# A change to a kernel

A Trainium2 kernel in raw Bass. Each change is traced through the code before it is run; then its result is given, and at the end why.

## The inputs

The reference program's inputs, by name, type and shape:

~~~text
x: float32 [16, 128, 256]
ctx_2048: float32 [16, 128, 256]
L0_attn_norm1_w: float32 [256]
L0_attn_left_W: float32 [256, 256]
L0_attn_left_b: float32 [256]
L0_attn_right_W: float32 [256, 256]
L0_attn_right_b: float32 [256]
L0_attn_conv_w: float32 [4, 256]
L0_attn_conv_b: float32 [256]
L0_attn_ga_W: float32 [256, 256]
L0_attn_ga_b: float32 [256]
L0_attn_gx_W: float32 [256, 256]
L0_attn_gx_b: float32 [256]
L0_attn_a_param: float32 [256]
L0_attn_out_W: float32 [256, 256]
L0_attn_out_b: float32 [256]
L0_attn_norm2_w: float32 [256]
L0_attn_up1_W: float32 [256, 768]
L0_attn_up1_b: float32 [768]
L0_attn_up2_W: float32 [256, 768]
L0_attn_up2_b: float32 [768]
L0_attn_down_W: float32 [768, 256]
L0_attn_down_b: float32 [256]
L0_xattn_ssm_kernel: float32 [16, 256]
L0_xattn_D: float32 [16]
L0_ffn_gate_w: float32 [64, 256]
L0_ffn_w_gate: float32 [64, 256, 176]
L0_ffn_w_up: float32 [64, 256, 176]
L0_ffn_w_down: float32 [64, 176, 256]
L0_ffn_sh_gate: float32 [352, 256]
L0_ffn_sh_up: float32 [352, 256]
L0_ffn_sh_down: float32 [256, 352]
~~~

## The kernel

This version passes the check below. Parts that the changes do not touch are left out, as marked.

~~~python
from contextlib import ExitStack
import concourse.bass as bass
from concourse import mybir
F32 = mybir.dt.float32
I32 = mybir.dt.int32
ALU = mybir.AluOpType
ACT = mybir.ActivationFunctionType
AX = mybir.AxisListType
P = 128
B, S, D = 16, 128, 256
T = B * S
C = D // P
G = 4
NB = B // G
TG = NB * S
# ... lines 16 to 18 left out
HEADS = S // HD
# ... lines 20 to 22 left out
E, FE, CAP, TOPK = 64, 176, 64, 6
FH = FE // 2
FS = 352
FSC = [128, 128, 96]
EP = E // 2
# ... lines 28 to 38 stand in the diff
                  ("ga_b", C), ("gx_b", C), ("a_param", C), ("up1_b", FJ), ("up2_b", FJ)):
    COLS[_name] = sum(n for _, n in COLS.values()), _n
NCOLS = sum(n for _, n in COLS.values())
DOFF = [sum(HD - k for k in range(d)) for d in range(HD)]
class Steps:
    def __init__(self, sem, per):
        self.sem, self.per = sem, per
    def begin(self, g):
        self.base, self.n = self.per * g, 0
    def did(self, ins):
        ins.then_inc(self.sem, 1)
        self.n += 1
        return self.base + self.n
# ... lines 52 to 55 left out
def build(nc, x, ctx_in, cols_in, outb_in, downb_in, d_in, kpad_in, wlr_in, wg_in, wo_in, wup_in, wdn_in,
          wgate_in, wsh_in, wshd_in, wgu_in, wd_in, out):
    v = Shared()
    v.x, v.ctx_in, v.cols_in, v.outb_in, v.downb_in, v.d_in, v.kpad_in, v.wlr_in, v.wg_in = \
# ... lines 60 to 68 stand in the diff
        def sem(name):
            return stack.enter_context(nc.semaphore(name))
        v.cols = sb("cols", [P, NCOLS])
        v.outb, v.downb = sb("outb", [P, D]), sb("downb", [P, D])
# ... lines 73 to 85 stand in the diff
        v.x3T = sb("x3T", [P, C, TG])
        v.votes = sb("votes", [P, NB, E])
        v.cand = sb("cand", [E, CAP + TG])
        v.sgl = sb("sgl", [P, 2, TG])
        v.shh = sb("shh", [P, len(FSC), TG])
# ... lines 91 to 98 stand in the diff
        def take(n, region=None):
            v = (region or wregion)[:, at[0]:at[0] + n]
            at[0] += n
            return v
        v.wlr = take(C * 2 * D).rearrange("p (c n) -> p c n", c=C)
        v.wg = take(C * 2 * D).rearrange("p (c n) -> p c n", c=C)
        v.wo = take(C * D).rearrange("p (c n) -> p c n", c=C)
        v.wup = take(C * 2 * F).rearrange("p (c n) -> p c n", c=C)
        v.wdn = take(FJ * D).rearrange("p (c n) -> p c n", c=FJ)
        v.toep = take(HEADS * 2 * P).rearrange("p (h n) -> p h n", h=HEADS)
        def expert_weights(n, region):
            wgu = [take(2 * C * 2 * FE, region).rearrange("p (e c n) -> p e c n", e=2, c=C) for _ in range(n)]
            wd = [take(2 * 2 * D, region).rearrange("p (e f n) -> p e f n", e=2, f=2) for _ in range(n)]
            return list(zip(wgu, wd))
        at[0] = 0
        w_ring = expert_weights(4, wregion)
        v.he = take(2 * FE).rearrange("p (k n) -> p k n", k=2)
# ... lines 116 to 122 stand in the diff
        v.xn = take(NB * D, hregion).rearrange("p (b n) -> p b n", b=NB)
        v.xT = take(C * TG, hregion).rearrange("p (c n) -> p c n", c=C)
        v.left = take(C * TG, hregion).rearrange("p (c n) -> p c n", c=C)
        rt = take(C * NB * (S + 3), hregion)
        v.rtv = rt.rearrange("p (c b n) -> p c b n", c=C, b=NB)
        v.hs = take(C * TG, hregion).rearrange("p (c n) -> p c n", c=C)
        v.cv = take(C * TG, hregion).rearrange("p (c n) -> p c n", c=C)
        v.mlp = take(FJ * TG, hregion).rearrange("p (c n) -> p c n", c=FJ)
        v.ri = v.mlp[:, 0:4, :]
        v.th = v.mlp[:, 4:6, :]
        v.xo = take(NB * D, hregion).rearrange("p (b n) -> p b n", b=NB)
        v.xs = take(NB * D, hregion).rearrange("p (b n) -> p b n", b=NB)
        v.gl = take(2 * TG, hregion).rearrange("p (k n) -> p k n", k=2)
        at[0] = 0
# ... lines 137 to 142 stand in the diff
        v.kv = take(2 * C * 4 * PW, cregion).rearrange("p (k c h n) -> p k c h n", k=2, c=C, h=4)
        v.ycv = take(C * HEADS * PW, cregion).rearrange("p (c h n) -> p c h n", c=C, h=HEADS)
        v.q = take(C * HEADS * HD * NB, cregion).rearrange("p (c h n) -> p c h n", c=C, h=HEADS)
        v.acc = take(C * HEADS * HD * NB, cregion).rearrange("p (c h n) -> p c h n", c=C, h=HEADS)
        v.tmp = take(2 * C * HEADS * (HD - 1) * NB, cregion).rearrange("p (t c h n) -> p t c h n", t=2, c=C, h=HEADS)
        at[0] = 0
# ... lines 149 to 154 stand in the diff
        v.rows = sb("rows", [P, NB, ROW])
        v.logit = sb("logit", [P, NB, E])
# ... lines 157 to 168 stand in the diff
        v.tb = [stack.enter_context(nc.psum_tensor(f"tb{k}", [P, 512], F32)) for k in range(2)]
        v.mb = [stack.enter_context(nc.psum_tensor(f"mb{k}", [P, 512], F32)) for k in range(4)]
        v.kb = [stack.enter_context(nc.psum_tensor(f"kb{k}", [P, 512], F32)) for k in range(2)]
        names = """consts_in weights_in x_in ctx_in_s idn tables lru_s d_done tnum_s shw_in zero_out
            kv_ready conv_done conv_evac
            ss1_s rms1_s inv1_s xn_s x_tr xT_s lr_done left_s right_s cvs gates_done gate_s act_a th_s dve_h
# ... lines 175 to 182 stand in the diff
            sync_program(nc, block, v)
            pool_program(nc, block, v)
            act_program(nc, block, v)
# ... lines 186 to 191 left out
def wait(e, sem, value):
    if not (isinstance(value, int) and value <= 0):
        e.wait_ge(sem, value)
def wait_apart(e, v, sem, value):
    if not isinstance(value, int):
        value = e.to_reg(value)
        e.wait_ge(v.s["consts_s"], 1)
    e.wait_ge(sem, value)
# ... lines 200 to 205 left out
def sync_program(nc, block, v):
    s = v.s
    @block.sync
    def _(e):
        def load_x(g):
# ... lines 211 to 214 left out
            e.dma_start(v.xin, v.x[bass.ds(g * NB, NB), :, :].rearrange("b s d -> s b d")).then_inc(s["x_in"], 16)
        def load_ctx(g):
            if not (isinstance(g, int) and g == 0):
                wait_apart(e, v, s["kv_ready"], 4 * g)
            e.dma_start(v.ctxT[:], v.ctx_in[bass.ds(g, 1)].rearrange("o p c n -> (o p) c n")).then_inc(s["ctx_in_s"], 16)
        load_x(0)
        for dst, src in ((v.cols[:], v.cols_in), (v.outb[:], v.outb_in.to_broadcast((P, D))),
                         (v.downb[:], v.downb_in.to_broadcast((P, D))), (v.d_sb[:], v.d_in.to_broadcast((P, HEADS)))):
# ... lines 223 to 225 left out
        e.dma_start(v.krep_dram.rearrange("h (m n) -> h m n", n=KW), v.kpad_in[:, None, :].to_broadcast((HEADS, P, KW)))\
            .then_inc(s["krep_out"], 16)
        load_ctx(0)
        for dst, src in ((v.wgate[:], v.wgate_in), (v.wsh[:], v.wsh_in), (v.wshd[:], v.wshd_in)):
            e.dma_start(dst, src).then_inc(s["shw_in"], 16)
        e.wait_ge(s["krep_out"], 16)
# ... lines 232 to 241 stand in the diff
        def load_pair(p, place, name):
            e.dma_start(place[0], v.wgu_in[p:p + 1].rearrange("o p e c n -> (o p) e c n")).then_inc(s[name], 16)
            e.dma_start(place[1][0:FH], v.wd_in[p:p + 1].rearrange("o p e f n -> (o p) e f n")).then_inc(s[name], 16)
        load_pair(0, v.ring[0], "wring0")
        e.wait_ge(s["x2_s"], 4 * G)
        for p in range(1, 5):
            load_pair(p, v.ring[p], f"wring{p}")
        e.wait_ge(s["conv_done"], HEADS * G)
        for p in range(5, 9):
            load_pair(p, v.ring[p], f"wring{p}")
        e.wait_ge(s["o_tr"], 2 * G)
        for p in range(9, WRING):
            load_pair(p, v.ring[p], f"wring{p}")
        for p in range(WRING, EP):
            e.wait_ge(s["dn_done"], p - WRING + 1)
            load_pair(p, v.ring[p % WRING], f"wring{p % WRING}")
# ... lines 258 to 282 stand in the diff
def pool_program(nc, block, v):
    s = v.s
    psteps = Steps(s["qpool"], QSTEPS)
    @block.gpsimd
    def _(e):
        e.memset(v.zeros[:], 0.0).then_inc(s["idn"], 1)
        e.memset(v.ident[:], 0.0).then_inc(s["idn"], 1)
        e.wait_ge(s["idn"], 2)
# ... lines 291 to 300 stand in the diff
        dtmp = v.ycv[:, 0, :, 0:P]
        e.tensor_tensor(dtmp, v.ident[:, None, :].to_broadcast((P, HEADS, P)),
                        v.d_sb[:, :, None].to_broadcast((P, HEADS, P)), ALU.mult).then_inc(s["d_done"], 1)
        e.wait_ge(s["d_done"], 1)
        e.tensor_tensor(v.toep[:, :, 0:P], v.toep[:, :, 0:P], dtmp, ALU.add).then_inc(s["d_done"], 1)
# ... lines 306 to 314 left out
        def step(gh, gt, gs):
# ... lines 316 to 331 left out
            if gh is not None:
# ... lines 333 to 336 left out
                e.tensor_tensor(v.xs, v.xs, v.xo, ALU.add).then_inc(s["xs_s"], 1)
            if gt is not None:
# ... lines 339 to 341 left out
                for f in query_products(e, v, psteps, slice(HEADS_DVE, HEADS)):
# ... lines 343 to 345 left out
                store_sums(gs)
            if gt is not None:
                wait(e, s["rows_s"], gt + 1)
# ... lines 349 to 379 stand in the diff
            if i >= LAG:
                scatter(i - LAG)
def act_program(nc, block, v):
    s = v.s
    mb, kb = v.mb, v.kb
    @block.scalar
    def _(e):
        def softplus():
# ... lines 388 to 392 left out
            e.activation(v.lru[:, 0], v.lru[:, 0], ACT.Exp, scale=-1.0).then_inc(s["lru_s"], 1)
            e.wait_ge(s["lru_s"], 2)
            e.wait_ge(s["consts_s"], 1)
            e.activation(v.lru[:, 0], v.lru[:, 0], ACT.Ln, bias=v.one[:]).then_inc(s["lru_s"], 1)
            e.activation(v.lru[:, 2], ap, ACT.Relu).then_inc(s["lru_s"], 1)
        def silu_shared(g, f):
            n, bank = FSC[f], (mb[0], mb[2], kb[0])[f]
# ... lines 400 to 402 left out
            e.activation(v.sgl[0:n, f % 2, :], bank[0:n, :], ACT.Silu).then_inc(s["shg_s"], 1)
        def step(gh, gt, gs):
# ... lines 405 to 413 left out
            if head:
# ... lines 415 to 419 left out
                if not tail:
                    e.wait_ge(s["consts_s"], 1)
                e.activation(v.rms1, v.ss1, ACT.Sqrt, scale=1.0 / D, bias=v.eps_rms[:]).then_inc(s["rms1_s"], 1)
                if not tail:
                    softplus()
            if tail:
                wait(e, s["lnA_s"], gt + 1)
                e.activation(v.sdA, v.mv[:, 0, :, 1], ACT.Sqrt, bias=v.eps_ln[:]).then_inc(s["sdA_s"], 1)
# ... lines 428 to 430 left out
            if head:
                for c in range(C):
                    wait(e, s["lr_done"], 4 * gh + c + 1)
                    e.activation(v.rtv[:, c, :, 3:], mb[c][:].rearrange("p (b n) -> p b n", b=NB), ACT.Identity,
                                 bias=col(v, "right_b", c)).then_inc(s["right_s"], 1)
                for c in range(C):
                    wait(e, s["lr_done"], 4 * gh + C + c + 1)
                    e.activation(v.left[:, c, :], mb[C + c][:], ACT.Gelu, bias=col(v, "left_b", c)).then_inc(s["left_s"], 1)
# ... lines 439 to 441 left out
            if head:
# ... lines 443 to 448 left out
                for c in range(C):
                    e.activation(v.th[:, c, :], v.ri[:, c, :], ACT.Tanh, scale=v.lru[:, 0, c:c + 1]).then_inc(s["th_s"], 1)
                for c in range(C):
                    e.activation(v.ri[:, c, :], v.ri[:, c, :], ACT.Exp, scale=v.lru[:, 1, c:c + 1]).then_inc(s["act_a"], 1)
# ... lines 453 to 455 left out
            if head:
                for c in range(C):
                    wait(e, s["dve_h"], HDVE * gh + 3 + 2 * c)
                    e.activation(v.th[:, c, :], v.th[:, c, :], ACT.Sqrt).then_inc(s["mult_s"], 1)
# ... lines 460 to 462 left out
            if head:
# ... lines 464 to 468 left out
                e.activation(v.rms2, v.ss2, ACT.Sqrt, scale=1.0 / D, bias=v.eps_rms[:]).then_inc(s["rms2_s"], 1)
            if gs is not None and not head:
                silu_shared(gs, 2)
            if head:
                for j in range(FJ):
# ... lines 474 to 478 left out
                    e.activation(v.gl[:, j % 2, :], v.mb[2 * j % 4][:], ACT.Gelu, bias=col(v, "up1_b", j))\
                        .then_inc(s["gelu_s"], 1)
            if tail:
                wait(e, s["lnB_s"], gt + 1)
                e.activation(v.sdB, v.mv[:, 1, :, 1], ACT.Sqrt, bias=v.eps_ln[:]).then_inc(s["sdB_s"], 1)
                for k in range(2):
                    wait(e, s["x3_tr"], 2 * gt + k + 1)
                    if gs is not None:
                        wait(e, s["shu_done"], 2 * len(FSC) * (gs + 1))
                    e.activation(v.x3T[:, :, k * 2 * S:(k + 1) * 2 * S].rearrange("p c (b s) -> p b c s", b=2),
# ... lines 489 to 495 stand in the diff
            silu_shared(G - 1, f)
        def hidden_columns(p):
            e.wait_ge(s["ht_done"], p + 1)
            if p >= 2:
                e.wait_ge(s["dn_done"], p - 1)
            e.activation(v.heT[0:FH, p % 2], mb[2 + p % 2][0:FH, 0:2 * P].rearrange("p (f n) -> p f n", f=2), ACT.Copy)\
                .then_inc(s["heT_s"], 1)
        def row_columns(p):
            e.wait_ge(s["g_tr"], p + 1)
            if p >= 2:
                e.wait_ge(s["gu_done"], p - 1)
            e.activation(v.xgT[:, p % 2], v.tb[p % 2][:, 0:C * P].rearrange("p (c n) -> p c n", c=C), ACT.Copy)\
                .then_inc(s["gT_s"], 1)
        def gate(p):
            e.wait_ge(s["gu_done"], p + 1)
            if p >= 2:
                e.wait_ge(s["he_s"], p - 1)
            e.activation(v.sge[:, p % 2, :], mb[p % 2][:, 0:FE], ACT.Silu).then_inc(s["sg_s"], 1)
        for i in range(EP + 3):
            if i >= 3:
                hidden_columns(i - 3)
            if i < EP:
# ... lines 518 to 528 stand in the diff
    @block.tensor
    def _(e):
        def transposes(src, k, done):
            for b in range(2):
                for c in range(C):
                    last = e.transpose(tb[k][:, (b * C + c) * P:(b * C + c + 1) * P], src[:, 2 * k + b, c * P:(c + 1) * P],
                                       v.ident[:])
            last.then_inc(s[done], 1)
        def dense(bank, w, n0, rhs, done):
            for c in range(C):
                last = e.matmul(bank, w[:, c, n0:n0 + P], rhs[:, c, :], start=(c == 0), stop=(c == C - 1))
# ... lines 540 to 546 stand in the diff
        def shared_up(g, f, free):
            n, banks = FSC[f], ((mb[0], mb[1]), (mb[2], mb[3]), (kb[0], kb[1]))[f]
            for k in range(2):
# ... lines 550 to 566 left out
        def step(gh, gt, gs):
# ... lines 568 to 582 left out
                    wait(e, s["conv_evac"], HEADS * gt + h - 3)
                    conv(h)
            if head:
# ... lines 586 to 592 stand in the diff
                wait_apart(e, v, s["y_s"], 2 * gt + 2)
                wait_apart(e, v, s["dve_r"], RDVE * gt)
                votes_by_expert(gs)
            if head:
                e.wait_ge(s["weights_in"], 16 * 5)
                wait(e, s["xT_s"], 4 * gh + 4)
                for k in range(4):
                    if tail:
                        wait(e, s["conv_evac"], HEADS * gt + 5 + k)
                    dense(mb[k][:], v.wlr, (k + 2) % 4 * P, v.xT, "lr_done")
            if tail:
# ... lines 604 to 610 stand in the diff
                    if head:
                        wait(e, s["right_s"] if h < 10 else s["left_s"], 2 * gh + h % 2 + 1)
                    else:
# ... lines 614 to 709 left out
            if tail:
                e.wait_ge(s["shw_in"], 16 * 3)
                if not head:
                    keep_clock(mb[1], 6)
                wait(e, s["x3_s"], 4 * gt + 4)
                for k in range(2):
                    transposes(v.rows, k, "x3_tr")
            if tail:
                wait(e, s["x3T_s"], 2 * gt + 2)
                for b in range(NB):
                    for c in range(C):
                        last = e.matmul(tb[0][:, b * E:(b + 1) * E], v.x3T[:, c, b * S:(b + 1) * S], v.wgate[:, c, :],
                                        start=(c == 0), stop=(c == C - 1))
                last.then_inc(s["logit_done"], 1)
# ... lines 724 to 730 stand in the diff
        votes_by_expert(G - 1)
        shared_up(G - 1, 1, [(s["x3T_s"], 2 * G)] * 2)
        shared_up(G - 1, 2, [(s["voteT_s"], G)] * 2)
        e.wait_ge(s["shh_s"], NF * G)
        shared_down(G - 1, [0])
        e.wait_ge(s["pick_s"], PDVE * (G - 1) + 17)
        e.transpose(tb[0][:, 0:E], v.firstd[:].rearrange("p k n -> p (k n)"), v.ident[0:E, 0:E]).then_inc(s["pickT_s"], 1)
        shared_down(G - 1, [1])
        e.wait_ge(s["idx_s"], 2)
        e.wait_ge(s["sh_s"], 2 * G)
        e.wait_ge(s["shh_s"], NF * G)
        def place_rows(p):
            e.wait_ge(s[f"gat{p % RING}"], 16 * (p // RING) + 16)
            if p >= 2:
                e.wait_ge(s["gT_s"], p - 1)
            for c in range(C):
                last = e.transpose(tb[p % 2][:, c * P:(c + 1) * P], v.xg[:, p % RING, c * P:(c + 1) * P], v.ident[:])
            last.then_inc(s["g_tr"], 1)
        def gate_up(p):
            wgu = v.ring[p % WRING][0]
            e.wait_ge(s["gT_s"], p + 1)
            e.wait_ge(s[f"wring{p % WRING}"], 32 * (p // WRING) + 32)
            if p >= 2:
                e.wait_ge(s["he_s"], p - 1)
# ... lines 755 to 758 left out
            last.then_inc(s["gu_done"], 1)
        def hidden_turned(p):
            e.wait_ge(s["he_s"], p + 1)
            if p >= 2:
                e.wait_ge(s["heT_s"], p - 1)
            for f in range(2):
                last = e.transpose(mb[2 + p % 2][0:FH, f * P:(f + 1) * P], v.he[:, p % 2, f * FH:(f + 1) * FH], v.ident[:])
            last.then_inc(s["ht_done"], 1)
        def down(p):
            wd = v.ring[p % WRING][1]
            e.wait_ge(s["heT_s"], p + 1)
            if p >= 2:
                e.wait_ge(s["dout_s"], p - 1)
            for f in range(2):
                for x in range(2):
                    last = e.matmul(kb[p % 2][x * CAP:(x + 1) * CAP, 0:D], v.heT[0:FH, p % 2, f, x * CAP:(x + 1) * CAP],
                                    wd[0:FH, x, f, :], start=(f == 0), stop=(f == 1))
            last.then_inc(s["dn_done"], 1)
        for i in range(EP + 3):
            if i < EP:
                place_rows(i)
            if 1 <= i <= EP:
                gate_up(i - 1)
            if i >= 3:
# ... lines 783 to 802 stand in the diff
        n = (HD - d) * NB
        y = v.ycv[:, :, heads, DOFF[d] * NB:DOFF[d] * NB + n]
        if d == 0:
            steps.did(e.tensor_tensor(v.acc[:, :, heads, :], v.q[:, :, heads, :], y, ALU.mult))
        else:
            wait(e, steps.sem, steps.base + steps.n)
            steps.did(e.tensor_tensor(v.tmp[:, t, :, heads, 0:n], v.q[:, :, heads, cols], y, ALU.mult))
    def add(d, t, cols):
        n = (HD - d) * NB
        wait(e, steps.sem, steps.base + steps.n - (1 if t == 0 else 0))
        steps.did(e.tensor_tensor(v.acc[:, :, heads, cols], v.acc[:, :, heads, cols], v.tmp[:, t, :, heads, 0:n], ALU.add))
# ... lines 814 to 819 left out
def dve_program(nc, block, v):
    s = v.s
    tb, mb, kb = v.tb, v.mb, v.kb
    hsteps, rsteps, qsteps = Steps(s["dve_h"], HDVE), Steps(s["dve_r"], RDVE), Steps(s["qstep"], QSTEPS)
# ... lines 824 to 826 left out
    def _(e):
        e.memset(v.eps_rms[:], EPS_RMS)
        e.memset(v.eps_ln[:], EPS_LN)
        e.memset(v.one[:], 1.0)
        e.memset(v.ones[:], 1.0)
# ... lines 832 to 841 stand in the diff
                e.tensor_scalar(dst[:, b, :], src[:, b, :], inv[:, b:b + 1], None, ALU.mult).then_inc(s[done], 1)
        def feature_copy(k, name, done):
            for c in range(C):
                e.tensor_scalar(v.xT[:, c, k * 2 * S:(k + 1) * 2 * S].rearrange("p (b s) -> p b s", b=2),
                                tb[k][:].rearrange("p (b c s) -> p b c s", b=2, c=C)[:, :, c, :],
                                col(v, name, c), None, ALU.mult).then_inc(s[done], 1)
        def votes_in(g):
            psteps.begin(g)
            wait(e, s["vote_tr"], g + 1)
            e.tensor_copy(v.cand[:, CAP:], kb[0][0:E, :]).then_inc(s["voteT_s"], 1)
            wait_apart(e, v, s["voteT_s"], g + 1)
        def rounds(a, b):
            for k in range(a, b):
                m = v.first[:, 8 * k:8 * k + 8]
                if k:
                    wait_apart(e, v, psteps.sem, psteps.base + psteps.n)
# ... lines 858 to 860 left out
        def keep_first():
            wait(e, psteps.sem, psteps.base + psteps.n)
            psteps.did(e.tensor_copy(v.cand[:, 0:CAP], v.first[:]))
            psteps.end()
        def shared_rows(g, f):
            n, bank = FSC[f], (mb[1], mb[3], kb[1])[f]
            wait(e, s["shg_s"], NF * g + f + 1)
            wait(e, s["shu_done"], (NF * g + f) * 2 + 2)
            e.tensor_tensor(v.shh[0:n, f, :], bank[0:n, :], v.sgl[0:n, f % 2, :], ALU.mult).then_inc(s["shh_s"], 1)
        def shared_sums(g):
            for k in range(2):
                wait(e, s["shd_done"], 2 * g + k + 1)
                e.tensor_tensor(v.u[:, 2 * k:2 * k + 2, :], kb[k][:].rearrange("p (b n) -> p b n", b=2),
                                v.rows[:, 2 * k:2 * k + 2, 0:D], ALU.add).then_inc(s["sh_s"], 1)
        def step(gh, gt, gs):
            head, tail = gh is not None, gt is not None
            if head:
                hsteps.begin(gh)
                wait(e, s["rms1_s"], gh + 1)
                e.reciprocal(v.inv1, v.rms1).then_inc(s["inv1_s"], 1)
                wait(e, s["inv1_s"], gh + 1)
                norm_apply(v.xn, v.xin, v.inv1, "xn_s")
            if tail:
                wait(e, s["sdA_s"], gt + 1)
                e.reciprocal(v.isA, v.sdA).then_inc(s["isA_s"], 1)
                wait(e, s["isA_s"], gt + 1)
                for b in range(NB):
                    e.tensor_scalar(v.x2[:, b, :], v.xs[:, b, :], v.mv[:, 0, b, 0:1], v.isA[:, b:b + 1],
                                    ALU.subtract, ALU.mult).then_inc(s["x2_s"], 1)
            if head:
# ... lines 891 to 895 left out
                if not tail:
                    e.wait_ge(s["lru_s"], 4)
                    e.tensor_tensor(v.lru[:, 0], v.lru[:, 0], v.lru[:, 2], ALU.add).then_inc(s["lru_s"], 1)
                    e.wait_ge(s["lru_s"], 5)
                    e.tensor_scalar(v.lru[:, 1], v.lru[:, 0], -LRU_C, None, ALU.mult)
                    e.tensor_scalar(v.lru[:, 0], v.lru[:, 0], LRU_C, None, ALU.mult).then_inc(s["lru_s"], 1)
# ... lines 902 to 904 left out
            if head:
# ... lines 906 to 910 left out
                for k in range(1, 4):
                    for c in range(C):
                        o = v.cv[:, c, :].rearrange("p (b n) -> p b n", b=NB)
                        wait(e, s["cvs"], 8 * gh + 2 * k - 1 + c)
                        e.scalar_tensor_tensor(out=o, in0=v.rtv[:, c, :, k:k + S], scalar=col(v, "conv_w", C * k + c),
                                               in1=o, op0=ALU.mult, op1=ALU.add).then_inc(s["cvs"], 1)
            if tail:
                for k in range(2):
                    wait(e, s["x2_tr"], 2 * gt + k + 1)
                    e.tensor_copy(v.q.rearrange("p c h (i b) -> p b c (h i)", b=NB)[:, 2 * k:2 * k + 2],
                                  tb[k][:].rearrange("p (b c s) -> p b c s", b=2, c=C)).then_inc(s["q_s"], 1)
# ... lines 922 to 924 left out
            if head:
# ... lines 926 to 938 left out
                for c in range(C):
# ... lines 940 to 945 left out
                    e.tensor_tensor(v.left[:, c, :], v.left[:, c, :], v.hs[:, c, :], ALU.mult).then_inc(s["lr_s"], 1)
# ... lines 947 to 949 left out
            if head:
                for k in range(2):
                    wait(e, s["out_done"], 2 * gh + k + 1)
                    wait(e, s["xo_s"], gh + 1)
                    e.tensor_tensor(v.xo[:, 2 * k:2 * k + 2, :], kb[k][:].rearrange("p (b n) -> p b n", b=2),
                                    v.xo[:, 2 * k:2 * k + 2, :], ALU.add).then_inc(s["x1_s"], 1)
# ... lines 956 to 969 left out
            if head:
                for j in range(FJ):
# ... lines 972 to 977 left out
                    e.scalar_tensor_tensor(out=v.mlp[:, j, :], in0=mb[(2 * j + 1) % 4][:], scalar=col(v, "up2_b", j),
                                           in1=v.gl[:, j % 2, :], op0=ALU.add, op1=ALU.mult).then_inc(s["h_s"], 1)
# ... lines 980 to 988 left out
            if tail:
                qsteps.end()
                rsteps.begin(gt)
                if gs is not None:
                    wait(e, s["sums_out"], 16 * gs + 16)
                for k in range(2):
                    wait(e, s["o_tr"], 2 * gt + k + 1)
                    e.tensor_tensor(v.u[:, 2 * k:2 * k + 2, :], tb[k][:].rearrange("p (b n) -> p b n", b=2),
                                    v.x2[:, 2 * k:2 * k + 2, :], ALU.add).then_inc(s["u_s"], 1)
# ... lines 998 to 1006 left out
                e.reciprocal(v.isB, v.sdB).then_inc(s["isB_s"], 1)
                wait(e, s["isB_s"], gt + 1)
                wait(e, s["rows_out"], 16 * gt + 16)
                for b in range(NB):
                    e.tensor_scalar(v.rows[:, b, 0:D], v.u[:, b, :], v.mv[:, 1, b, 0:1], v.isB[:, b:b + 1],
                                    ALU.subtract, ALU.mult).then_inc(s["x3_s"], 1)
            def residual(k):
                wait(e, s["down_done"], 2 * gh + k + 1)
                wait(e, s["xs_s"], 2 * gh + 2)
                e.tensor_tensor(v.xs[:, 2 * k:2 * k + 2, :], kb[k][:].rearrange("p (b n) -> p b n", b=2),
                                v.xs[:, 2 * k:2 * k + 2, :], ALU.add).then_inc(s["y_s"], 1)
# ... lines 1018 to 1023 left out
            if tail:
                r, sem_r = rsteps, rsteps.sem
                lg = tb[0][:, 0:NB * E].rearrange("p (b n) -> p b n", b=NB)
                wait(e, s["logit_done"], gt + 1)
                e.tensor_reduce(v.mx, lg, AX.X, ALU.max).then_inc(s["mx_s"], 1)
                wait(e, s["mx_s"], gt + 1)
                e.tensor_tensor(v.logit[:], lg, v.mx[:, :, None].to_broadcast((P, NB, E)), ALU.subtract)\
                    .then_inc(s["logit_read"], 1)
# ... lines 1032 to 1038 left out
            if tail:
                wait(e, s["exp_s"], gt + 1)
                n = r.did(e.tensor_reduce(v.sm, v.logit[:], AX.X, ALU.add))
                wait(e, sem_r, n)
                n = r.did(e.reciprocal(v.sm, v.sm))
                wait(e, sem_r, n)
                pv = v.pp[:, :, 2:]
                n = r.did(e.tensor_tensor(pv, v.logit[:], v.sm[:, :, None].to_broadcast((P, NB, E)), ALU.mult))
                wait_apart(e, v, sem_r, n)
# ... lines 1048 to 1054 stand in the diff
                n = r.did(last)
# ... lines 1056 to 1073 stand in the diff
        rounds(0, 2)
        for f in range(2):
            shared_rows(G - 1, f)
        rounds(2, 4)
        shared_rows(G - 1, 2)
        rounds(4, 8)
        e.wait_ge(psteps.sem, PDVE * (G - 1) + 16)
        for k in range(2):
            last = e.tensor_scalar(v.firstd[:, k, :], v.first[:], -1.0, 4096.0, ALU.mult, ALU.add)
        psteps.did(last)
        epilogue(nc, e, v, lambda: shared_sums(G - 1))
def epilogue(nc, e, v, last_sums):
    s = v.s
# ... lines 1087 to 1105 stand in the diff
            e.wait_ge(s["ht_done"], p - 1)
        e.tensor_tensor(v.he[:, p % 2, :], mb[p % 2][:, FE:2 * FE], v.sge[:, p % 2, :], ALU.mult).then_inc(s["he_s"], 1)
    def weighted(p):
# ... lines 1109 to 1156 stand in the diff
    import numpy as _np
    import concourse.bacc as _bacc
    from concourse import mybir as _mybir
    from concourse.bass_utils import run_bass_kernel_spmd as _run
    a = {k: _np.asarray(w) for k, w in inputs.items()}
    at = lambda n: a["L0_attn_" + n]
    ff = lambda n: a["L0_ffn_" + n]
    column = lambda w: w.reshape(-1, P).T
    cols = _np.concatenate([column(at("norm1_w")), column(at("norm2_w")), column(at("left_b")), column(at("right_b")),
                            column(at("conv_b"))] + [column(at("conv_w")[k]) for k in range(4)] +
                           [column(at(n)) for n in ("ga_b", "gx_b", "a_param", "up1_b", "up2_b")], axis=1)
    both = lambda m, n: _by_chunk(_np, _np.concatenate([at(m), at(n)], axis=1))
# ... lines 1169 to 1196 left out
~~~

## The check

Each version is built for the chip and then run in the instruction-level simulator with its race detector on. The run must end, and the outputs must be finite and agree with the reference within bounds. A version can fail by a data race, a semaphore race, a deadlock, NaN or inf, wrong values, a read of memory that it has not written, or a refusal by the build. The simulator fills memory that was never written with NaN and refuses most reads of bytes that still belong to an earlier tile.

## Change 1, to the kernel above

~~~diff
--- before.py
+++ after.py
@@ -28,11 +28,13 @@
 RING = 8
 DRING = 6
 WRING = 12
-ROW = D + 2 * E
-NZ = T * (TOPK + 1)
-ZR = TOPK + 1
+ROW = D + E
+YR = 4
+NY = (T + P) * YR
+NBLK = T // P
 KW = P - 1 + D
-FR = 4
+DVE_SUMS = (3, 7, 11, 15)
+PE_SUMS = tuple(b for b in range(NBLK) if b not in DVE_SUMS)
 EPS_RMS, EPS_LN, LRU_C = 1e-8, 1e-5, 8.0
 COLS = {}
 for _name, _n in (("norm1", C), ("norm2", C), ("left_b", C), ("right_b", C), ("conv_b", C), ("conv_w", 4 * C),
@@ -60,9 +62,9 @@
         x, ctx_in, cols_in, outb_in, downb_in, d_in, kpad_in, wlr_in, wg_in
     v.wo_in, v.wup_in, v.wdn_in, v.wgate_in, v.wsh_in, v.wshd_in, v.wgu_in, v.wd_in, v.out = \
         wo_in, wup_in, wdn_in, wgate_in, wsh_in, wshd_in, wgu_in, wd_in, out
-    v.rows_dram = nc.dram_tensor("rows_dram", (T + 1, ROW), F32, kind="Internal").ap()
+    v.rows_dram = nc.dram_tensor("rows_dram", (T + P, ROW), F32, kind="Internal").ap()
     v.krep_dram = nc.dram_tensor("krep_dram", (HEADS, P * KW), F32, kind="Internal").ap()
-    v.z_dram = nc.dram_tensor("z_dram", (NZ, D), F32, kind="Internal").ap()
+    v.y_dram = nc.dram_tensor("y_dram", (NY, D), F32, kind="Internal").ap()
     with ExitStack() as stack:
         def sb(name, shape, dt=F32):
             return stack.enter_context(nc.sbuf_tensor(name, shape, dt))
@@ -73,13 +75,13 @@
         v.d_sb = sb("d_sb", [P, HEADS])
         v.ident = sb("ident", [P, P])
         v.ones = sb("ones", [P, NB * E])
-        v.zeros = sb("zeros", [P, 512])
+        v.zeros = sb("zeros", [P, (YR - 1) * D])
         v.table = sb("table", [P, 1])
         v.eps_rms, v.eps_ln, v.one = sb("eps_rms", [P, 1]), sb("eps_ln", [P, 1]), sb("one", [P, 1])
         v.lru = sb("lru", [P, 3, C])
         v.tnum = sb("tnum", [P, NB])
-        v.zbase = sb("zbase", [P, NB])
-        v.empty_row = sb("empty_row", [1, ROW])
+        v.trash = sb("trash", [P, 1])
+        v.yoff = sb("yoff", [P, EP])
         v.wsh = sb("wsh", [P, C, 2 * FS])
         v.wshd = sb("wshd", [P, len(FSC), D])
         v.wgate = sb("wgate", [P, C, E])
@@ -91,8 +93,8 @@
         v.first = sb("first", [E, CAP])
         v.firstd = sb("firstd", [E, 2, CAP])
         v.idx_all = sb("idx_all", [P, EP], I32)
-        v.z_all = sb("z_all", [P, EP], I32)
-        v.pz_all = sb("pz_all", [P, EP, 2])
+        v.y_all = sb("y_all", [P, EP], I32)
+        v.prob = sb("prob", [P, EP])
         wextra = sb("wextra", [P, 2 * C * 2 * FE + 4 * D])
         wregion = sb("wregion", [P, 11264])
         at = [0]
@@ -116,7 +118,7 @@
         v.sge = take(2 * FE).rearrange("p (k n) -> p k n", k=2)
         v.heT = take(2 * 2 * P).rearrange("p (k f n) -> p k f n", k=2, f=2)
         at[0] = 0
-        v.zin = take(FR * ZR * D).rearrange("p (k n) -> p k n", k=FR)
+        yin_w = take(NBLK // 2 * YR * D).rearrange("p (k n) -> p k n", k=NBLK // 2)
         hregion = sb("hregion", [P, 13400])
         at[0] = 0
         v.xin = take(NB * D, hregion).rearrange("p (b n) -> p b n", b=NB)
@@ -137,6 +139,9 @@
         h_ring = expert_weights(4, hregion)
         v.xg = take(RING * ROW, hregion).rearrange("p (r n) -> p r n", r=RING)
         v.xgT = take(2 * C * P, hregion).rearrange("p (k c n) -> p k c n", k=2, c=C)
+        at[0] = 0
+        yin_h = take(NBLK // 2 * YR * D, hregion).rearrange("p (k n) -> p k n", k=NBLK // 2)
+        v.yin = [yin_w[:, k, :] for k in range(NBLK // 2)] + [yin_h[:, k, :] for k in range(NBLK // 2)]
         v.ctxT = sb("ctxT", [P, C, S * NB])
         cregion = sb("cregion", [P, 10752])
         at[0] = 0
@@ -149,6 +154,9 @@
         v.ring = h_ring + w_ring + expert_weights(WRING - 9, cregion)
         v.dout = take(DRING * D, cregion).rearrange("p (r n) -> p r n", r=DRING)
         at[0] = 0
+        v.fin = take(NBLK * D, cregion).rearrange("p (k n) -> p k n", k=NBLK)
+        v.ysum = take(NBLK * D, cregion).rearrange("p (k n) -> p k n", k=NBLK)
+        at[0] = 0
         v.ring = expert_weights(1, wextra) + v.ring
         v.x2 = sb("x2", [P, NB, D])
         v.u = sb("u", [P, NB, D])
@@ -157,12 +165,12 @@
         v.pp = sb("pp", [P, NB, E + 2])
         v.pr = sb("pr", [P, NB, E + 2])
         v.mask = sb("mask", [P, NB, E])
-        v.cum = sb("cum", [P, NB, E])
         v.m8 = sb("m8", [P, NB, 8])
         st = sb("st", [P, 12, NB])
-        v.bn = sb("bn", [P, 3, NB, 6])
-        v.mv = sb("mv", [P, 3, NB, 2])
-        v.sdF, v.isF = sb("sdF", [P, FR]), sb("isF", [P, FR])
+        v.bn = sb("bn", [P, 2, NB, 6])
+        v.mv = sb("mv", [P, 2, NB, 2])
+        v.bnF, v.mvF = sb("bnF", [P, NBLK, 6]), sb("mvF", [P, NBLK, 2])
+        v.sdF, v.isF, v.shF = sb("sdF", [P, NBLK]), sb("isF", [P, NBLK]), sb("shF", [P, NBLK])
         v.ss1, v.rms1, v.inv1 = st[:, 0], st[:, 1], st[:, 2]
         v.ss2, v.rms2, v.inv2 = st[:, 3], st[:, 4], st[:, 5]
         v.sdA, v.isA, v.sdB, v.isB, v.mx, v.sm = (st[:, k] for k in range(6, 12))
@@ -175,8 +183,8 @@
             mult_s lr_s out_done xo_s xs_s x1_s ss2_s rms2_s x1n_s x1_tr x1T_s up_done gelu_s h_s down_done y_s
             lnA_s sdA_s x2_s x2_tr q_s qstep qpool o_tr u_s lnB_s sdB_s x3_s x3_tr x3T_s logit_done logit_read exp_s
             dve_r rows_s rows_out vote_tr voteT_s pick_s pickT_s idx_s shu_done shg_s shh_s shd_done sh_s sums_out
-            pz_s zi_s g_tr gT_s gu_done sg_s he_s ht_done heT_s dn_done dout_s z0 z1 z2 z3 sum_pe sum_dve stats_s aggr_s fsd f_s out0 out1 out2 out3 isA_s isB_s isF_s mx_s consts_s krep_out""".split()
-        for n, count in (("wring", WRING), ("gat", RING), ("scat", DRING)):
+            prob_s yi_s trash_s g_tr gT_s gu_done sg_s he_s ht_done heT_s dn_done dout_s sum_pe sum_dve stats_s aggr_s fsd f_s out_s isA_s isB_s isF_s shF_s mx_s consts_s krep_out""".split()
+        for n, count in (("wring", WRING), ("gat", RING), ("scat", DRING), ("y", NBLK)):
             names += [f"{n}{k}" for k in range(count)]
         v.s = {n: sem(n) for n in names}
         with nc.Block() as block:
@@ -232,10 +240,12 @@
         k = v.krep_dram[0:HEADS, P - 1:P + 1]
         e.dma_start(v.toep, bass.AP(k.tensor, k.offset, [[KW - 1, P], [P * KW, HEADS], [1, 2 * P]])).then_inc(s["tables"], 16)
         e.wait_ge(s["idn"], 1)
-        zv = v.z_dram.rearrange("(k p m) d -> k p (m d)", k=8, p=P)
-        for k in range(8):
-            e.dma_start(zv[k].rearrange("p (r n) -> p r n", n=512), v.zeros[:, None, :].to_broadcast((P, NZ * D // 8 // P // 512, 512)))\
-                .then_inc(s["zero_out"], 16)
+        yv = v.y_dram.rearrange("(b p k) d -> p b (k d)", p=P, k=YR)
+        rest = (YR - 1) * D
+        for k in range(4):
+            e.dma_start(yv[:, 4 * k:4 * k + 4, D:], v.zeros[:, None, :].to_broadcast((P, 4, rest))).then_inc(s["zero_out"], 16)
+        e.dma_start(yv[:, NBLK, 0:rest], v.zeros[:]).then_inc(s["zero_out"], 16)
+        e.dma_start(yv[:, NBLK, rest:], v.zeros[:, 0:D]).then_inc(s["zero_out"], 16)
         with e.Fori(1, G) as g:
             load_x(g)
             load_ctx(g)
@@ -258,25 +268,14 @@
         for r in range(DRING):
             e.wait_ge(s[f"scat{r}"], 16 * len(range(r, EP, DRING)))
         e.wait_ge(s["sums_out"], 16 * G)
-        def load_sums(b, k):
-            e.dma_start(v.zin[:, k, :], v.z_dram[bass.ds(b * S * ZR, S * ZR), :].rearrange("(s k) d -> s (k d)", k=ZR))\
-                .then_inc(s[f"z{k}"], 16)
-        def store(b, k, n):
-            wait(e, s["f_s"], n)
-            e.dma_start(v.out[bass.ds(b, 1), :, :].rearrange("b s d -> (b s) d"), v.x2[:, k, :]).then_inc(s[f"out{k}"], 16)
-        for k in range(FR):
-            load_sums(k, k)
-        with e.Fori(1, B // FR) as i:
-            for k in range(FR):
-                wait(e, s["sum_pe" if k % 2 else "sum_dve"], (i - 1) * (FR // 2) + k // 2 + 1)
-                load_sums(FR * i + k, k)
-                store(FR * (i - 1) + k, k, FR * (i - 1) + k + 1)
-        for k in range(FR):
-            store(B - FR + k, k, B - FR + k + 1)
-        for k in range(FR):
-            e.wait_ge(s[f"out{k}"], 16 * (B // FR))
+        for b in range(NBLK):
+            e.dma_start(v.yin[b], v.y_dram[b * P * YR:(b + 1) * P * YR, :].rearrange("(s k) d -> s (k d)", k=YR)).then_inc(s[f"y{b}"], 16)
+        for b in range(NBLK):
+            e.wait_ge(s["f_s"], b + 1)
+            e.dma_start(v.out[b], v.fin[:, b, :]).then_inc(s["out_s"], 16)
+        e.wait_ge(s["out_s"], 16 * NBLK)
 HDVE = 12
-RDVE = 12
+RDVE = 9
 QSTEPS = 1 + 4 * (HD - 1)
 PDVE = 17
 LAG = 4
@@ -291,10 +290,9 @@
         e.affine_select(out=v.ident[:], in_=v.ident[:], compare_op=ALU.not_equal, fill=1.0, base=0,
                         pattern=[[-1, P]], channel_multiplier=1).then_inc(s["idn"], 1)
         e.iota(v.tnum[:], pattern=[[-S, NB]], base=4096, channel_multiplier=-1, allow_small_or_imprecise_dtypes=True)
-        e.iota(v.zbase[:], pattern=[[ZR * S - TOPK, NB]], base=0, channel_multiplier=ZR,
+        e.iota(v.trash[:], pattern=[[1, 1]], base=T, channel_multiplier=1,
                allow_small_or_imprecise_dtypes=True).then_inc(s["tnum_s"], 1)
-        e.wait_ge(s["logit_read"], 1)
-        e.dma_start(v.rows_dram[T:T + 1, :], v.empty_row[:]).then_inc(s["rows_out"], 16)
+        e.dma_start(v.rows_dram[T:T + P, :], v.zeros[:, 0:ROW]).then_inc(s["rows_out"], 16)
         e.wait_ge(s["tables"], 16)
         e.wait_ge(s["consts_in"], 16 * 4)
         e.wait_ge(s["idn"], 3)
@@ -349,31 +347,34 @@
                 e.dma_start(v.rows_dram[bass.ds(gt * TG, TG), :].rearrange("(b s) n -> s b n", s=S), v.rows[:])\
                     .then_inc(s["rows_out"], 16)
         def store_sums(g):
-            e.wait_ge(s["zero_out"], 16 * 8)
             wait(e, s["sh_s"], 2 * g + 2)
-            e.dma_start(v.z_dram.rearrange("(b s k) d -> s b k d", s=S, k=ZR)[:, bass.ds(g * NB, NB), TOPK, :], v.u[:])\
+            e.dma_start(v.y_dram.rearrange("(b s k) d -> s b k d", s=S, k=YR)[:, bass.ds(g * NB, NB), 0, :], v.u[:])\
                 .then_inc(s["sums_out"], 16)
         over_groups(e, step)
         def gather(p):
             r = p % RING
             if p >= RING:
                 e.wait_ge(s["g_tr"], p - RING + 1)
-                e.wait_ge(s["pz_s"], p - RING + 1)
+                e.wait_ge(s["prob_s"], p - RING + 1)
             e.indirect_dma_start(out=v.xg[:, r, :], out_offset=None, in_=v.rows_dram[:, :],
                                  in_offset=bass.IndirectOffsetOnAxis(ap=v.idx_all[:, p:p + 1], axis=0))\
                 .then_inc(s[f"gat{r}"], 16)
         def scatter(p):
             r = p % DRING
-            e.wait_ge(s["zi_s"], p + 1)
             e.wait_ge(s["dout_s"], p + 1)
-            e.indirect_dma_start(out=v.z_dram[:, :], out_offset=bass.IndirectOffsetOnAxis(ap=v.z_all[:, p:p + 1], axis=0),
-                                 in_=v.dout[:, r, :], in_offset=None, bounds_check=NZ - 1, oob_is_err=False)\
+            if p >= 2:
+                e.wait_ge(s[f"scat{(p - 2) % DRING}"], 16 * ((p - 2) // DRING) + 16)
+            e.indirect_dma_start(out=v.y_dram[:, :], out_offset=bass.IndirectOffsetOnAxis(ap=v.y_all[:, p:p + 1], axis=0),
+                                 in_=v.dout[:, r, :], in_offset=None, compute_op=ALU.add, oob_is_err=True)\
                 .then_inc(s[f"scat{r}"], 16)
         e.wait_ge(s["rows_out"], 16 * (G + 1))
         e.wait_ge(s["idx_s"], 2)
         for p in range(RING):
             gather(p)
         store_sums(G - 1)
+        e.wait_ge(s["yi_s"], 1)
+        e.wait_ge(s["zero_out"], 16 * 6)
+        e.wait_ge(s["sums_out"], 16 * G)
         for i in range(EP + LAG):
             if i + RING < EP:
                 gather(i + RING)
@@ -489,7 +490,7 @@
                                  v.tb[k][:].rearrange("p (b c s) -> p b c s", b=2, c=C), ACT.Copy)\
                         .then_inc(s["x3T_s"], 1)
             if tail:
-                wait(e, s["logit_read"], gt + 2)
+                wait(e, s["logit_read"], gt + 1)
                 e.activation(v.logit[:], v.logit[:], ACT.Exp).then_inc(s["exp_s"], 1)
         over_groups(e, step)
         for f in range(len(FSC)):
@@ -518,11 +519,22 @@
                 row_columns(i)
             if 1 <= i <= EP:
                 gate(i - 1)
-        with e.Fori(0, B // FR) as i:
-            for k in range(FR):
-                n = i * FR + k
-                wait(e, s["aggr_s"], n + 1)
-                e.activation(v.sdF[:, k:k + 1], v.mv[:, 2, k, 1:2], ACT.Sqrt, bias=v.eps_ln[:]).then_inc(s["fsd"], 1)
+        def deviation(b):
+            e.wait_ge(s["aggr_s"], b + 1)
+            e.activation(v.sdF[:, b:b + 1], v.mvF[:, b, 1:2], ACT.Sqrt, bias=v.eps_ln[:]).then_inc(s["fsd"], 1)
+        def normalise(b):
+            e.wait_ge(s["shF_s"], b + 1)
+            e.activation(v.fin[:, b, :], block_sum(v, b), ACT.Identity, bias=v.shF[:, b:b + 1], scale=v.isF[:, b:b + 1])\
+                .then_inc(s["f_s"], 1)
+        for b in range(NBLK + 1):
+            if b < NBLK:
+                deviation(b)
+            if b >= 1:
+                normalise(b - 1)
+def block_sum(v, b):
+    if b in DVE_SUMS:
+        return v.ysum[:, b, :]
+    return (v.tb + v.mb + v.kb)[PE_SUMS.index(b) % 8][:, 0:D]
 def pe_program(nc, block, v):
     s = v.s
     tb, mb, kb = v.tb, v.mb, v.kb
@@ -540,7 +552,7 @@
             last.then_inc(s[done], 1)
         def keep_clock(bank, n):
             for _ in range(n):
-                e.matmul(bank[:], v.ident[:], v.zeros[:], start=True, stop=True)
+                e.matmul(bank[:], v.ident[:], v.zeros[:, 0:512], start=True, stop=True)
         e.wait_ge(s["idn"], 3)
         keep_clock(mb[0], 8)
         NF = len(FSC)
@@ -586,7 +598,7 @@
                 wait(e, s["xn_s"], 4 * gh + 4)
                 if gs is not None:
                     wait(e, s["x3T_s"], 2 * gt)
-                    wait(e, s["logit_read"], gt + 1)
+                    wait(e, s["logit_read"], gt)
                 for k in range(2):
                     transposes(v.xn, k, "x_tr")
             if gs is not None:
@@ -604,7 +616,7 @@
                 wait(e, s["x2_s"], 4 * gt + 4)
                 if not head:
                     wait(e, s["x3T_s"], 2 * gt)
-                    wait(e, s["logit_read"], gt + 1)
+                    wait(e, s["logit_read"], gt)
                 for k in range(2):
                     transposes(v.x2, k, "x2_tr")
                 for h in range(8, 12):
@@ -724,7 +736,7 @@
             if head:
                 down([(1, 1)], True)
         over_groups(e, step)
-        e.wait_ge(s["logit_read"], G + 1)
+        e.wait_ge(s["logit_read"], G)
         shared_up(G - 1, 0, [(s["x3T_s"], 2 * G)] * 2)
         e.wait_ge(s["sh_s"], 2 * (G - 1))
         e.wait_ge(s["dve_r"], RDVE * G)
@@ -783,20 +795,14 @@
                 down(i - 3)
             if 2 <= i <= EP + 1:
                 hidden_turned(i - 2)
-        def sums(i, first):
-            for k in range(1, FR, 2):
-                if first:
-                    e.wait_ge(s["dout_s"], EP)
-                else:
-                    wait(e, s["f_s"], (i - 1) * FR + k + 1)
-                wait(e, s[f"z{k}"], 16 * i + 16)
-                for z in range(ZR):
-                    last = e.matmul(kb[k // 2][:, 0:D], v.ident[:], v.zin[:, k, z * D:(z + 1) * D],
-                                    start=(z == 0), stop=(z == ZR - 1))
-                last.then_inc(s["sum_pe"], 1)
-        sums(0, True)
-        with e.Fori(1, B // FR) as i:
-            sums(i, False)
+        e.wait_ge(s["dout_s"], EP)
+        for n, b in enumerate(PE_SUMS):
+            if n >= 8:
+                e.wait_ge(s["f_s"], PE_SUMS[n - 8] + 1)
+            e.wait_ge(s[f"y{b}"], 16)
+            for k in range(YR):
+                last = e.matmul(block_sum(v, b), v.ident[:], v.yin[b][:, k * D:(k + 1) * D], start=(k == 0), stop=(k == YR - 1))
+            last.then_inc(s["sum_pe"], 1)
 def query_products(e, v, steps, heads):
     parts = []
     def product(d, t, cols):
@@ -832,10 +838,11 @@
         e.memset(v.pp[:], 2.0)
         e.memset(v.rtv[:, :, :, 0:3], 0.0)
         e.memset(v.cand[:], 0.0)
-        e.memset(v.empty_row[:], 0.0)
-        e.memset(v.idx_all[:], T).then_inc(s["consts_s"], 1)
+        for x in range(2):
+            for k in range(2):
+                last = e.memset(v.yoff[x * CAP:(x + 1) * CAP, k::2], float(2 * k + x))
+        last.then_inc(s["consts_s"], 1)
         e.wait_ge(s["consts_s"], 1)
-        e.memset(v.empty_row[0:1, D:ROW], float(4 * NZ)).then_inc(s["logit_read"], 1)
         e.wait_ge(s["tnum_s"], 1)
         def norm_apply(dst, src, inv, done):
             for b in range(NB):
@@ -1048,7 +1055,7 @@
                 for b in range(NB):
                     last = e.max(v.m8[:, b, :], v.pp[:, b, :])
                 n = r.did(last)
-                e.tensor_copy(v.rows[:, :, D::2], pv)
+                e.tensor_copy(v.rows[:, :, D:], pv).then_inc(s["rows_s"], 1)
                 wait_apart(e, v, sem_r, n)
                 for b in range(NB):
                     last = e.match_replace(v.pr[:, b, :], v.m8[:, b, :], v.pp[:, b, :], -1.0)
@@ -1056,18 +1063,10 @@
                 wait(e, sem_r, n)
                 n = r.did(e.tensor_scalar(v.mask[:], v.pr[:, :, 2:], 0.0, None, ALU.is_lt))
                 wait(e, sem_r, n)
-                r.did(e.tensor_tensor(v.votes[:], v.mask[:],
-                                      v.tnum[:, :, None].to_broadcast((P, NB, E)), ALU.mult))
-                n = r.did(e.tensor_tensor_scan(v.cum[:].rearrange("p b n -> p (b n)"), v.ones[:],
-                                               v.mask[:].rearrange("p b n -> p (b n)"), 0.0, ALU.mult, ALU.add))
+                n = r.did(e.tensor_tensor(v.votes[:], v.mask[:],
+                                          v.tnum[:, :, None].to_broadcast((P, NB, E)), ALU.mult))
                 wait(e, sem_r, n)
-                n = r.did(e.tensor_tensor(v.cum[:], v.cum[:], v.mask[:], ALU.subtract))
-                wait(e, sem_r, n)
-                e.tensor_tensor(v.rows[:, :, D + 1::2], v.cum[:], v.zbase[:, :, None].to_broadcast((P, NB, E)), ALU.add)\
-                    .then_inc(s["rows_s"], 1)
                 r.did(e.tensor_scalar(v.tnum[:], v.tnum[:], float(-TG), None, ALU.add))
-                wait(e, s["rows_s"], gt + 1)
-                r.did(e.tensor_scalar(v.zbase[:], v.zbase[:], float(ZR * TG), None, ALU.add))
                 r.end()
         over_groups(e, step)
         votes_in(G - 1)
@@ -1087,19 +1086,19 @@
     tb, mb, kb = v.tb, v.mb, v.kb
     e.wait_ge(s["pickT_s"], 1)
     for x in range(2):
-        e.tensor_scalar(v.idx_all[x * CAP:(x + 1) * CAP, 0:EP], tb[0][x * CAP:(x + 1) * CAP, x:E:2], float(T), None, ALU.min)\
-            .then_inc(s["idx_s"], 1)
+        rows = slice(x * CAP, (x + 1) * CAP)
+        e.tensor_scalar(v.idx_all[rows, 0:EP], tb[0][rows, x:E:2], v.trash[rows], None, ALU.min).then_inc(s["idx_s"], 1)
     e.wait_ge(s["idx_s"], 2)
+    e.scalar_tensor_tensor(out=v.y_all[:], in0=v.idx_all[:], scalar=float(YR), in1=v.yoff[:], op0=ALU.mult, op1=ALU.add)\
+        .then_inc(s["yi_s"], 1)
     last_sums()
-    def places(p):
+    def chances(p):
         r = p % RING
         e.wait_ge(s[f"gat{r}"], 16 * (p // RING) + 16)
         for x in range(2):
-            last = e.tensor_copy(v.pz_all[x * CAP:(x + 1) * CAP, p, :],
-                                 v.xg[x * CAP:(x + 1) * CAP, r, D + 4 * p + 2 * x:D + 4 * p + 2 * x + 2])
-        last.then_inc(s["pz_s"], 1)
-        e.wait_ge(s["pz_s"], p + 1)
-        e.tensor_copy(v.z_all[:, p:p + 1], v.pz_all[:, p, 1:2]).then_inc(s["zi_s"], 1)
+            last = e.tensor_copy(v.prob[x * CAP:(x + 1) * CAP, p:p + 1],
+                                 v.xg[x * CAP:(x + 1) * CAP, r, D + 2 * p + x:D + 2 * p + x + 1])
+        last.then_inc(s["prob_s"], 1)
     def hidden(p):
         e.wait_ge(s["sg_s"], p + 1)
         if p >= 2:
@@ -1109,48 +1108,44 @@
         e.wait_ge(s["dn_done"], p + 1)
         if p >= DRING:
             e.wait_ge(s[f"scat{p % DRING}"], 16 * (p // DRING))
-        e.tensor_scalar(v.dout[:, p % DRING, :], kb[p % 2][:, 0:D], v.pz_all[:, p, 0:1], None, ALU.mult)\
+        e.wait_ge(s["prob_s"], p + 1)
+        e.tensor_scalar(v.dout[:, p % DRING, :], kb[p % 2][:, 0:D], v.prob[:, p:p + 1], None, ALU.mult)\
             .then_inc(s["dout_s"], 1)
     for i in range(EP + LAG):
         if i < EP:
-            places(i)
+            chances(i)
         if i >= LAG:
             weighted(i - LAG)
         if 1 <= i <= EP:
             hidden(i - 1)
-    def sums_of(k):
-        return kb[k // 2][:, 0:D] if k % 2 else v.u[:, k, :]
-    def statistics(i, k):
-        if k % 2:
-            wait(e, s["sum_pe"], i * (FR // 2) + k // 2 + 1)
+    def statistics(b):
+        if b in DVE_SUMS:
+            e.wait_ge(s[f"y{b}"], 16)
+            e.tensor_reduce(block_sum(v, b), v.yin[b].rearrange("p (k d) -> p d k", k=YR), AX.X, ALU.add).then_inc(s["sum_dve"], 1)
+            e.wait_ge(s["sum_dve"], DVE_SUMS.index(b) + 1)
         else:
-            wait(e, s[f"z{k}"], 16 * i + 16)
-            e.tensor_reduce(sums_of(k), v.zin[:, k, :].rearrange("p (k d) -> p d k", k=ZR), AX.X, ALU.add)\
-                .then_inc(s["sum_dve"], 1)
-            wait(e, s["sum_dve"], i * (FR // 2) + k // 2 + 1)
-        e.bn_stats(v.bn[:, 2, k, :], sums_of(k)).then_inc(s["stats_s"], 1)
-    def spread(i, k):
-        wait_apart(e, v, s["stats_s"], i * FR + k + 1)
-        e.bn_aggr(v.mv[:, 2, k, :], v.bn[:, 2, k, :]).then_inc(s["aggr_s"], 1)
-    def normalise(i, k, first):
-        n = i * FR + k
-        wait(e, s["fsd"], n + 1)
-        e.reciprocal(v.isF[:, k:k + 1], v.sdF[:, k:k + 1]).then_inc(s["isF_s"], 1)
-        wait(e, s["isF_s"], n + 1)
-        if not first:
-            wait(e, s[f"out{k}"], 16 * i)
-        e.tensor_scalar(v.x2[:, k, :], sums_of(k), v.mv[:, 2, k, 0:1], v.isF[:, k:k + 1], ALU.subtract, ALU.mult)\
-            .then_inc(s["f_s"], 1)
-    def final(i, first):
-        for k in range(FR):
-            statistics(i, k)
-            if k:
-                normalise(i, k - 1, first)
-            spread(i, k)
-        normalise(i, FR - 1, first)
-    final(0, True)
-    with e.Fori(1, B // FR) as i:
-        final(i, False)
+            e.wait_ge(s["sum_pe"], PE_SUMS.index(b) + 1)
+        e.bn_stats(v.bnF[:, b, :], block_sum(v, b)).then_inc(s["stats_s"], 1)
+    def spread(b):
+        e.wait_ge(s["stats_s"], b + 1)
+        e.bn_aggr(v.mvF[:, b, :], v.bnF[:, b, :]).then_inc(s["aggr_s"], 1)
+    def scales(b):
+        e.wait_ge(s["fsd"], b + 1)
+        e.reciprocal(v.isF[:, b:b + 1], v.sdF[:, b:b + 1]).then_inc(s["isF_s"], 1)
+    def shifts(b):
+        e.wait_ge(s["isF_s"], b + 1)
+        e.scalar_tensor_tensor(out=v.shF[:, b:b + 1], in0=v.mvF[:, b, 0:1], scalar=-1.0, in1=v.isF[:, b:b + 1],
+                               op0=ALU.mult, op1=ALU.mult).then_inc(s["shF_s"], 1)
+    e.wait_ge(s["scat0"], 16 * len(range(0, EP, DRING)))
+    for b in range(NBLK + 1):
+        if b < NBLK:
+            statistics(b)
+        if b >= 1:
+            scales(b - 1)
+        if b < NBLK:
+            spread(b)
+        if b >= 1:
+            shifts(b - 1)
 def _by_chunk(np_, a):
     return np_.ascontiguousarray(a.reshape(-1, P, a.shape[-1]).transpose(1, 0, 2))
 def kernel(**inputs):
~~~

### Trace

1. The hunks in order.
- Constants: ROW 384 to 320, YR=4, NY=(2048+128)·4=8704, NBLK=16, DVE_SUMS 3,7,11,15, PE_SUMS the other twelve.
- DRAM: `rows_dram` grows to T+P rows, and `y_dram` replaces `z_dram`.
- SBUF: `zeros` is 768 wide. `trash`, `yoff`, `prob`, `bnF`, `mvF`, `shF` are new. `cum`, `zbase`, `pz_all`, `empty_row` go.
- Overlays: `yin_w` in wregion, `yin_h` in hregion, `fin` and `ysum` in cregion.
- Semaphores: `y0..y15`, `prob_s`, `yi_s`, `trash_s`, `shF_s`, `out_s` come; z, zi, pz and outN go.
- Sync: six zero DMAs, sixteen loads, sixteen stores.
- Pool: trash iota and rows, accumulating scatter.
- ACT, PE, DVE: `logit_read` counts drop by one, RDVE becomes 9, the final stage is unrolled.

2. Space. The additions are 256 (`zeros`), 1, 32, 32, 96+32 and 40 floats. The removals are 384+64+256+4+256 (`rows`) and 32 or more. SBUF shrinks.
Regions: hregion holds 4·2432=9728, plus xg 8·320=2560, plus xgT 512, giving 12800 of 13400. `yin_w` and `yin_h` are 8·4·256=8192 each, inside 11264 and 13400. `fin` plus `ysum` is 8192 of 10752. All fit.

3. Are all bytes of `y_dram` written before use? `yv` is [128, 17, 1024]. DMAs k=0..3 fill blocks 0..15, columns 256..1023. The last two fill block 16, columns 0..767 and 768..1023. Slot 0 of blocks 0..15 comes from `store_sums`, `[:, bass.ds(g * NB, NB), 0, :]`, for g=0..3. Every byte has one initial writer. The wait on `zero_out` was removed inside `store_sums`, but slot 0 of blocks 0..15 is disjoint from the zeroed columns, so no order is needed there. Before scattering, the pool waits `zero_out` 16·6, matching six DMAs, and `sums_out` 16·G.

4. Index values. `tb[0]` holds 4096 minus vote: a token below 2048, or 4096 where empty. The min with `v.trash[rows]` = 2048+partition gives a distinct trash row per partition. The scalar is a [64,1] fp32 pointer on the matching partitions, legal beside a PSUM input. The old `idx_all` memset is gone, but x=0 and x=1 write all 128 partitions over EP=32 columns. `y_all` = 4·idx + yoff, with yoff = 2·(p%2)+x. Its maximum is 4·2175+3 = 8703, inside NY. All numbers are below 2^24, so fp32 is exact. `yoff` gets four memsets covering both halves and both parities, and the last increments `consts_s` once.

5. Can accumulating scatters lose additions? The Trainium skill, page "DMA: Bandwidth & Descriptors", says repeated indices within one DMA lose addends and that overlapping accumulates need the earlier semaphore. Within DMA p, x=0 and x=1 go to different slots, the tokens of one expert are distinct, and trash rows differ by partition. Across DMAs, p=5 uses slots 2,3 and p=4 uses slots 0,1, so they are disjoint. p=5 against p=3 shares slots, and the code waits `scat{3}` ≥ 16. p=31: p-2=29, 29%6=5, 29//6=4, so scat5 ≥ 80; DMAs 5,11,17,23,29 give exactly 80. p=8 waits scat0 ≥ 32 for DMAs 0 and 6. DMA 12 is issued by the pool only behind this wait, so nothing else can fill that count. p-4 follows transitively. The issuer is GpSimd, as accumulate requires.

6. Could the pool's new waits form a cycle? `yi_s` is raised by DVE before `last_sums()`. `sums_out` needs `store_sums(G-1)`, which waits `sh_s` 2G from `last_sums`, fed by PE `shared_down`. PE waits only `idx_s`, `sh_s` and `shh_s` beyond that. DVE then runs `chances`, fed by the eight gathers already issued before `store_sums(G-1)`. `gather(8)` waits `prob_s` ≥ 1 and `g_tr` ≥ 1, both from gather 0. `weighted(6)` waits scat0 ≥ 16, raised by scatter 0. No cycle.

7. Router rows. `tensor_copy(v.rows[:, :, D:], pv)` copies [P,4,64] to [P,4,64]. `pv` was waited for by `wait_apart(e, v, sem_r, n)`. It now raises `rows_s`, once per group as before. The store it releases needs columns 0:D, written earlier by the `x3_s` instructions; PE's wait for x3_s, the logits and `logit_done` lie between, so they have completed. Rows reuse waits `rows_out` 16·gt+16: one trash store plus gt group stores. `chances` reads D+2p+x, at most 256+63=319, inside ROW. Trash rows are zero, so their product is zero.

8. RDVE. The removed `did` calls are scan, subtract and zbase: three. 12−3=9, and the visible printed eight plus one unseen agree with the passing 12. Votes are complete at 9·(g+1), which PE waits as `RDVE * gt` and `RDVE * G`.

9. `logit_read`. The initial memset increment is gone. Group gt brings the count to gt+1, so ACT waits gt+1, PE waits gt before reusing tb, and the end waits G. The pool's wait is removed. Lines 614 to 709 are left out, so any further wait there cannot be checked.

10. Trash row source: `zeros[:, 0:ROW]` is written before `idn` 2, which the pool waits. `keep_clock` now slices 512 columns, legal for one bank.

11. Do the overlays race? `yin` covers ring weights. Sync first waits every scat{r}: r=0 gives 96, r=1 gives 96, r=2..5 give 80. Scatter 31 follows `dout_s` 32, which follows `dn_done` 32, so PE has read all weights. `ysum` block 15 is at 7936..8191, over dout slots 2 and 3 (7808..8319). DVE writes it after `y15`, issued after all scat waits, so the DMA reads of dout ended. `fin` is written after `shF_s`, which chains from `y0`.

12. PSUM in the final stage. Banks: blocks 0,1→tb0,tb1; 2,4,5,6→mb0..3; 8,9→kb; 10,12→tb; 13,14→mb0,mb1. PE first waits `dout_s` EP, after the last kb read; tb and mb reads precede it through gT, sg, he and heT. For n=8, b=10, it waits f_s ≥ 1; n=11, b=14, waits f_s ≥ 5, the reads of block 4. DVE `bn_stats` on a bank completes before ACT reads it, via stats, aggr, fsd, isF and shF. Each bank has a single open group with its own start.

13. Loop order. b=0: DVE stats 0, aggr 0; ACT sdF 0. b=1: DVE stats 1, scales 0 (fsd 1), spread 1, shifts 0; ACT deviation 1 (aggr 2), normalise 0 (shF 1). b=15: DVE waits y15; b=16: scales and shifts 15, then ACT normalise 15. PE at b=10 needs f_s 1, long met. It ends.
The formula isF·sum + (−mean·isF) is correct. Pointer scale and bias are legal on ScalarE. `bn_aggr` to `shifts` is ordered through fsd. `out_s` has mixed DMAs in flight, but only the full 256 is awaited.

14. Weighing: no fault was found. The riskiest new access is the read-modify-write scatter of shared slots, closed by `e.wait_ge(s[f"scat{(p - 2) % DRING}"], 16 * ((p - 2) // DRING) + 16)` and the two-parity `yoff`. Remaining doubt lies in left-out lines and in how finely the race detector separates the interleaved slots. The forecast is a pass.

Verdict before the run: it passes the check (chance of passing: 82 in 100).

### Result

The version passed the check.

## Why change 1 passed

A near version failed with a data race:

~~~text
PsumBankConflict: PSUM bank conflict (core 0): DVE READ(tb0) and the earlier PE WRITE(tb0) both use PSUM bank 0, partitions 0-31, and nothing orders them: the earlier instruction is PE instruction #1203 and engine DVE is only synchronized with PE instructions through #1199.
Prior Instruction I-3393 :  PE Matmult out=[dt.float32@tb0_set+256:[[512, 128], [1, 256]]] in=[dt.float32@wregion_set+1792:[[11264, 128], [1, 256]], dt.float32@ident_set:[[128, 128], [1, 128]]] start_tensor_calc=False stop_tensor_calc=True tile_size=(128, 128) tile_position=(0, 0)  update:S[sum_pe]++1
[cut]
~~~

From that version to this one:

~~~diff
--- before.py
+++ after.py
@@ -35,4 +35,5 @@
 KW = P - 1 + D
 DVE_SUMS = (3, 7, 11, 15)
+PE_SUMS = tuple(b for b in range(NBLK) if b not in DVE_SUMS)
 EPS_RMS, EPS_LN, LRU_C = 1e-8, 1e-5, 8.0
 COLS = {}
@@ -534,5 +535,5 @@
     if b in DVE_SUMS:
         return v.ysum[:, b, :]
-    return (v.tb + v.mb + v.kb)[b // 2][:, b % 2 * D:(b % 2 + 1) * D]
+    return (v.tb + v.mb + v.kb)[PE_SUMS.index(b) % 8][:, 0:D]
 def pe_program(nc, block, v):
     s = v.s
@@ -796,10 +797,11 @@
                 hidden_turned(i - 2)
         e.wait_ge(s["dout_s"], EP)
-        for b in range(NBLK):
-            if b not in DVE_SUMS:
-                e.wait_ge(s[f"y{b}"], 16)
-                for k in range(YR):
-                    last = e.matmul(block_sum(v, b), v.ident[:], v.yin[b][:, k * D:(k + 1) * D], start=(k == 0), stop=(k == YR - 1))
-                last.then_inc(s["sum_pe"], 1)
+        for n, b in enumerate(PE_SUMS):
+            if n >= 8:
+                e.wait_ge(s["f_s"], PE_SUMS[n - 8] + 1)
+            e.wait_ge(s[f"y{b}"], 16)
+            for k in range(YR):
+                last = e.matmul(block_sum(v, b), v.ident[:], v.yin[b][:, k * D:(k + 1) * D], start=(k == 0), stop=(k == YR - 1))
+            last.then_inc(s["sum_pe"], 1)
 def query_products(e, v, steps, heads):
     parts = []
@@ -1123,5 +1125,5 @@
             e.wait_ge(s["sum_dve"], DVE_SUMS.index(b) + 1)
         else:
-            e.wait_ge(s["sum_pe"], b + 1 - len([k for k in DVE_SUMS if k < b]))
+            e.wait_ge(s["sum_pe"], PE_SUMS.index(b) + 1)
         e.bn_stats(v.bnF[:, b, :], block_sum(v, b)).then_inc(s["stats_s"], 1)
     def spread(b):
~~~

The final sums could most easily have broken in PSUM. PE writes one block's sum while DVE and ACT still read another. The near version placed blocks by `[b // 2][:, b % 2 * D:(b % 2 + 1) * D]`, so blocks 0 and 1 shared tb0.

The message shows this. PE writes `tb0_set+256` from `wregion_set+1792`, which is block 1, k=3 (1024 + 768). The DVE read is likely `bn_stats` of block 0. Its wait on `sum_pe` covers block 0 only, so nothing orders block 1's write against the read. Disjoint columns do not help: the message and the Trainium skill's PSUM page both count by bank and partitions.

Here `PE_SUMS.index(b) % 8` with `[:, 0:D]` gives the first eight PE blocks a bank each. Blocks 10, 12, 13 and 14 reuse tb0, tb1, mb0 and mb1, behind `e.wait_ge(s["f_s"], PE_SUMS[n - 8] + 1)`. Those waits are f_s ≥ 1, 2, 3 and 5. `f_s` rises on ACT's last read of a block, and that read follows DVE's `bn_stats` through `stats_s`, `aggr_s`, `fsd`, `isF_s` and `shF_s`.

The accumulating scatter is kept sound by its wait on scatter p−2 and by the two slot pairs that `yoff` sets.

The trace in hindsight. The forecast was right. Step 12 decided it: its bank map, f_s ≥ 1 for block 10 and f_s ≥ 5 for block 14 all recount. Step 14 ranked the scatter as riskiest, while the near version broke in the banks.

Step 6 names `idx_s`, `sh_s` and `shh_s`, which are the waits printed after the last `shared_down`. It does not mention that before `shared_down(G - 1, [1])` PE waits `pick_s` ≥ PDVE·(G−1)+17. DVE raises that before `epilogue`, so there is still no cycle.

Step 8 took one `did` from unseen lines, and step 9 left waits in lines 614 to 709 open. The pass settles both for the simulator, together with step 14's doubt about the interleaved slots. A chip was not run.

To carry over. When per-block sums are placed in PSUM for one engine to write while others read, map each block to its bank, and check that every access to a bank is ordered against every access by another engine to the same bank and 32-partition quadrant, reads against reads included, whichever block it touches; disjoint columns do not separate engines.
